# A change to a kernel

A Trainium2 kernel in raw Bass. Each change is traced through the code before it is run; then its result is given, and at the end why.

## The inputs

From the reference program:

~~~python
kernel_name = 'mk_perceiver_d1_seqx_r4_9c2898'
~~~

The reference program's inputs, by name, type and shape:

~~~text
x: float32 [16, 64, 1024]
ctx_4096: float32 [16, 1024, 1024]
L0_xattn_x1_scale: float32 [1]
L0_xattn_x1_zp: float32 [1]
L0_xattn_x2_scale: float32 [1]
L0_xattn_x2_zp: float32 [1]
L0_attn_Wqkv: float32 [1024, 1088]
L0_attn_Wo: float32 [1024, 1024]
L0_ffn_weight: float32 [1024, 1024]
L0_ffn_bias: float32 [1024]
L0_ffn_gate_w: float32 [8, 1024]
L0_ffn_in_channel_scale: float32 [8, 1024]
L0_ffn_out_channel_scale: float32 [8, 1024]
~~~

## The kernel

This version passes the check below. Parts that the changes do not touch are left out, as marked.

~~~python
from contextlib import ExitStack
import numpy as np
import concourse.bass as bass
from concourse import mybir
F32 = mybir.dt.float32
F16 = mybir.dt.float16
BF16 = mybir.dt.bfloat16
U8 = mybir.dt.uint8
FP8 = mybir.dt.float8e4
I16 = mybir.dt.int16
I32 = mybir.dt.int32
ALU = mybir.AluOpType
ACT = mybir.ActivationFunctionType
AX = mybir.AxisListType
P = 128
B, S, H = 16, 64, 1024
TILES = B * S // P
NH, D = 32, 32
NQKV = NH * D + 2 * D
KT = H // P
E = 8
HALF = 512
# ... lines 23 to 31 left out
UNITS = 66
def alibi_table():
# ... lines 34 to 38 left out
    t = np.where(d[None, :, None, :] <= 0, t, np.float32(NEG_INF))
    return np.ascontiguousarray(t.reshape(P, NH // 2 * S).astype(np.float32))
def wo_rows(wo):
    halves = wo.reshape(2, 2, 2, 2, 2, D, H).transpose(3, 0, 2, 1, 4, 5, 6)
    return halves.reshape(NH * D, H)
class Step:
# ... lines 45 to 54 stand in the diff
    @staticmethod
    def stages(i):
        return {"N": i + 1 < TILES, "F": 0 <= i < TILES, "M": 1 <= i <= TILES}
    def __init__(self, i):
        self.i = i
        has = self.stages(i)
        self.next, self.front, self.middle = has["N"], has["F"], has["M"]
        self.back = i >= 2
        self.names = [n for r, n in self.order(i) if has[r]]
        self.used = sum(self.stages(k)[r] for k in range(-1, i) for r, _ in self.order(k))
    def is_step(self, *steps):
        return self.i in steps
    def bank(self, name):
        return (self.used + self.names.index(name)) % 2
    def turn(self, name):
        return (self.used + self.names.index(name)) // 2
    def last_bank(self, back):
        return (self.used + 1 + back) % 2
    def turns_before(self, bank):
        return (self.used + 1 - bank) // 2
class Chain:
    def __init__(self, e, sem):
        self.e, self.sem, self.n = e, sem, 0
    def link(self, ins):
        ins.then_inc(self.sem, 1)
        self.n += 1
        self.e.wait_ge(self.sem, self.n)
def run_steps(first_half, second_half):
    second_half(Step(-1))
    for i in range(TILES + 2):
        first_half(Step(i))
        second_half(Step(i))
# ... lines 87 to 94 stand in the diff
            return ctx.enter_context(nc.sbuf_tensor(name, shape, dt))
        def sem(name):
            return ctx.enter_context(nc.semaphore(name))
        Wqkv = [sb(f"Wqkv_{p}", [P, KT, NQKV], F16) for p in ("hi", "lo")]
        Wo_hl = sb("Wo", [P, 2, KT, H], F16)
        Wo = [Wo_hl[:, p] for p in range(2)]
        sgn = sb("sgn", [P, KT, H], FP8)
        under_wo = Wo_hl[:, :, :, :].rearrange("p a k n -> p (a k n)").bitcast(F32)
        under_sgn = sgn[:, :, :].rearrange("p k n -> p (k n)").bitcast(F32)
# ... lines 104 to 116 stand in the diff
        quant = sb("quant", [P, 4], F32)
        (qS1, qZ1, qS2, qZ2) = (quant[:, k:k + 1] for k in range(4))
# ... lines 119 to 121 left out
        ring = sb("ring", [P, RING, 2 * H], F32)
# ... lines 123 to 126 left out
        X = [sb(f"X{k}", [P, H], F32) for k in range(2)]
        XN = sb("XN", [P, H], F32)
        X2 = sb("X2", [P, H], F32)
# ... lines 130 to 134 left out
        ln2T = sb("ln2T", [P, KT, P], F32)
# ... lines 136 to 140 left out
        Pr = sb("Pr", [P, 2, NH // 2 * S], F32)
        PT = [sb(f"PT_{p}", [P, 2, HALF], F16) for p in ("hi", "lo")]
        tok = sb("tok", [P, H], F32)
        st = [sb(f"st{k}", [P, 2, 6], F32) for k in range(3)]
        small = sb("small", [P, 21], F32)
        mv = [small[:, 2 * k:2 * k + 2] for k in range(3)]
        rstd = [small[:, 6 + 2 * k:8 + 2 * k] for k in range(3)]
        rowsum = small[:, 15:17]
# ... lines 149 to 153 left out
        rT = sb("rT", [4 * E, P], F16)
        C = ctx.enter_context(nc.psum_tensor("C", [P, 2, HALF], F32))
        T = ctx.enter_context(nc.psum_tensor("T", [P, 2, HALF], F32))
        R = ctx.enter_context(nc.psum_tensor("R", [P, 4, HALF], F32))
        s_quant = sem("s_quant")
        s_const = sem("s_const")
        s_alibi = sem("s_alibi")
        s_bias = sem("s_bias")
        s_warm = sem("s_warm")
        s_ld = [sem(f"s_ld{k}") for k in range(RING)]
# ... lines 164 to 173 stand in the diff
        s_ctx = sem("s_ctx")
        s_st = [sem(f"s_st{k}") for k in range(3)]
        s_rstd = [sem(f"s_rstd{k}") for k in range(3)]
        s_a = sem("s_a")
        s_row = sem("s_row")
        s_xc = sem("s_xc")
# ... lines 180 to 202 left out
        s_Ta = sem("s_Ta")
# ... lines 204 to 226 left out
        x_v = x.rearrange("b s h -> (b s) h").rearrange("(t p) h -> t p h", p=P)
# ... lines 228 to 238 left out
        def subtract_max(e, t, h, b):
            rows = Pr[:, b, h * HALF:(h + 1) * HALF].rearrange("p (g k) -> p g k", k=S)
            e.wait_ge(s_mx, t * 4 + 2 * h + b + 1)
            e.tensor_tensor(rows, rows, mx[:, b, 8 * h:8 * h + 8].unsqueeze(2).broadcast_to([P, 8, S]),
# ... lines 243 to 250 stand in the diff
            def load_piece(slot, use, dst, src):
                at_least(e, s_rf[slot], use)
                e.dma_start(dst, src).then_inc(s_ld[slot], 16)
            def load_context(t, first, count):
                for c in range(first, first + count):
                    pair, b = divmod(c, 2)
# ... lines 257 to 275 stand in the diff
                if s.is_step(0):
                    for k in range(KT):
                        e.dma_start(wqkv_raw[k], wqkv_v[:, k, :]).then_inc(s_lw[k], 16)
                if s.is_step(1):
                    for k in range(KT // 2):
                        load_piece(k, weight_uses("wo"), weight_piece(k), wo_v[:, 2 * k:2 * k + 2, :])
                    for k in range(KT // 2):
                        load_piece(k, weight_uses("ffn"), weight_piece(k), wt_v[:, 2 * k:2 * k + 2, :])
                    e.dma_start(bias_sb[:, :], bias.rearrange("(o n) -> o n", o=1)
# ... lines 285 to 291 stand in the diff
            chain = Chain(e, s_pool)
            link = chain.link
            e.memset(rs[:, 3:4], 0.0).then_inc(s_warm, 1)
            e.memset(bfill[:, BRING * H // 2:], BASE_PAIR).then_inc(s_fill, 1)
            for m in (ident, ident_h):
                link(e.memset(m[:, :], 0.0))
# ... lines 298 to 301 left out
            for h in range(2):
                link(e.memset(vbd[0][h * S:(h + 1) * S, :, 2 * D + h:2 * D + h + 1], 1.0))
            for k, value in enumerate((-0.5, EPS)):
                link(e.memset(consts[:, k:k + 1], value))
            e.nop().then_inc(s_init, 1)
            def inv_std(k, t):
                e.wait_ge(s_st[k], t + 1)
# ... lines 309 to 322 stand in the diff
                    subtract_max(e, s.i - 1, 1, 1)
                if s.is_step(1):
                    inv_std(1, s.i)
                for n in range(2):
                    if s.back:
# ... lines 328 to 330 left out
                            e.wait_ge(s_x2b, s.i - 1)
                        e.tensor_tensor(X2[:, cols], X2[:, cols], XL[:, cols], ALU.add).then_inc(s_y, 1)
# ... lines 333 to 339 stand in the diff
                if s.middle:
                    if s.is_step(1):
# ... lines 342 to 365 stand in the diff
                before = (t - 1) * 4 + 4 if c < 2 else (t - 1) * 4 + c // 2 + 1
                at_least(e, s_ctx, before if c < BRING else t * 4 + 1)
                e.activation(b8[:, c % BRING, :], ring[:, slot, :], ACT.Identity, scale=qR2,
                             bias=qZ2).then_inc(s_rf[slot], 1)
            def wqkv_hi(first, count):
                for k in range(first, first + count):
                    e.wait_ge(s_lw[k], 16)
                    e.activation(Wqkv[0][:, k, :], wqkv_raw[k], ACT.Identity, scale=C_W).then_inc(s_whi, 1)
            def wo_hi(k):
                e.wait_ge(s_ld[k], (weight_uses("wo") + 1) * 16)
                if k == 0:
                    e.wait_ge(s_wlo, KT)
                e.activation(Wo[0][:, 2 * k:2 * k + 2, :], weight_piece(k), ACT.Identity, scale=C_W)\
                    .then_inc(s_whi, 1)
            def sign(k):
                e.wait_ge(s_ld[k], (weight_uses("ffn") + 1) * 16)
                e.activation(sgn[:, 2 * k:2 * k + 2, :], weight_piece(k), ACT.Sign, scale=1.0,
                             saturate=False).then_inc(s_rf[k], 1)
            def exp(s, h, b):
                m = s.i - 1
                cols = slice(h * HALF, (h + 1) * HALF)
                e.wait_ge(s_sub[b], m * 2 + h + 1)
                e.activation(Pr[:, b, cols], Pr[:, b, cols], ACT.Exp).then_inc(s_exp, 1)
# ... lines 389 to 399 left out
            def pt_hi(s, h, b):
                n = (s.i - 1) * 4 + 2 * h + b
                e.wait_ge(s_PT, n + 1)
                at_least(e, s_pv, n - 1)
                hi_part(PT[0][:, b, :], T[:, s.bank(f"PT{h}{b}"), :], 1.0, s_pthi)
            def ta_hi(s, h):
                m = s.i - 1
                e.wait_ge(s_Ta, m * 2 + h + 1)
# ... lines 408 to 417 left out
            def kv_copy(s):
# ... lines 419 to 423 left out
                at_least(e, s_pv, s.i * 4)
                for b in range(2):
                    for h in range(2):
                        last = e.activation(vbd[0][h * S:(h + 1) * S, b, h * D:(h + 1) * D],
                                            C[b * S:(b + 1) * S, 0, D:2 * D], ACT.Identity, scale=dq)
                last.then_inc(s_vhi, 1)
# ... lines 430 to 437 stand in the diff
                e.wait_ge(s_qT, s.i * 2 + c + 1)
                if c == 0:
                    at_least(e, s_sc, s.i * 2)
                hi_part(qT[0][:, :, 4 * c:4 * c + 4, :].rearrange("p b g t -> p b (g t)"),
                        R[:, 2 + c, :].rearrange("p (b q) -> p b q", b=2), dq, s_qhi)
# ... lines 443 to 449 stand in the diff
                                        T[:, s.bank("Tk"), 0:P].rearrange("p (b k) -> p b k", b=2),
                                        ACT.Identity, scale=pair_sb[:, j:j + 1])
                last.then_inc(s_khi, 1)
            def t0_copy(s):
                bank = s.bank("T0")
                e.wait_ge(s_T0, s.i + 2)
                at_least(e, s_ctx, s.i * 4 + 4)
                e.activation(aT[:, :, :].rearrange("p k t -> p (k t)"), T[:, bank, :].bitcast(F16),
                             ACT.Identity).then_inc(s_free[bank], 1)
            def router_exp(s):
                m = s.i - 1
                e.wait_ge(s_nmx, m + 1)
                e.activation(rt[:, E:2 * E], rt[:, 0:E], ACT.Exp, bias=rs[:, 0:1]).then_inc(s_rexp, 1)
            def rt_copy(s):
# ... lines 464 to 466 left out
                hi_part(rT[:, :], T[0:4 * E, s.bank("rT"), :].bitcast(F16)[:, 0:P], 1.0,
                        s_free[s.bank("rT")])
            def xs_hi(s, c):
# ... lines 470 to 472 left out
                    e.wait_ge(s_qT, s.i * 2 + 2)
# ... lines 474 to 493 stand in the diff
                    conv(s.i, 6)
                if b:
                    outscale_copy(s)
                if m:
                    exp(s, 0, 0)
                    exp(s, 0, 1)
                    pt_hi(s, 0, 0)
                    pt_hi(s, 0, 1)
                if s.is_step(2):
# ... lines 503 to 560 stand in the diff
                if s.is_step(-1):
                    return entry()
                if s.is_step(0):
                    return second_half_0(s)
                if s.is_step(1):
# ... lines 566 to 572 stand in the diff
                    pt_hi(s, 1, 0)
                    pt_hi(s, 1, 1)
                if f:
                    conv(s.i, 7)
# ... lines 577 to 616 left out
        def _(e):
            chain = Chain(e, s_dve)
            link = chain.link
            def lo_part(dst, src, hi, scale, done):
                if scale == 1.0:
                    e.tensor_tensor(dst, src, hi, ALU.subtract).then_inc(done, 1)
                else:
# ... lines 624 to 630 stand in the diff
            e.wait_ge(s_prep, 1)
            link(e.reciprocal(qR1, qS1))
            link(e.tensor_scalar(zi32[:, :], qZ1, 0.0, 255.0, ALU.max, ALU.min))
            link(e.tensor_copy(qZi, zi32[:, :]))
            link(e.tensor_tensor(qF, qZi, qZ1, ALU.subtract))
            link(e.tensor_scalar(zflag[:, :], qF, 0.0, None, ALU.not_equal))
# ... lines 637 to 642 left out
            e.tensor_copy(zfrac[:, 2, :], qT2.broadcast_to([P, S])).then_inc(s_prep, 1)
            e.wait_ge(s_prep, 2)
            def wqkv_lo(first, count):
                for k in range(first, first + count):
                    e.wait_ge(s_whi, k + 1)
                    lo_part(Wqkv[1][:, k, :], wqkv_raw[k], Wqkv[0][:, k, :], C_W, s_wlo)
            def wo_lo(first, count):
                for k in range(first, first + count):
# ... lines 651 to 660 stand in the diff
                for h in halves:
                    half_stats(k, src, h)
                e.sem_inc(s_step, 1)
                e.bn_aggr(mv[k][:, :], st[k][:, :, :].rearrange("p a s -> p (a s)")).then_inc(s_st[k], 1)
            def norm(k, t, src, ins_done):
                e.wait_ge(s_rstd[k], t + 1)
# ... lines 667 to 691 stand in the diff
                e.wait_ge(s_xc, s.i + 1)
                e.scalar_tensor_tensor(src[:, :], C[:, :, :].rearrange("p a n -> p (a n)"), qS12,
                                       src[:, :], ALU.mult, ALU.add).then_inc(s_x1, 1)
                e.wait_ge(s_x1, s.i + 1)
                stats(1, src)
            def norm1(s):
                if s.back:
                    e.wait_ge(s_y, (s.i - 1) * 2)
                norm(1, s.i, X[s.i % 2], lambda ins: ins.then_inc(s_xl1, 1))
            def t1_lo(s, c):
                bank = s.bank(f"T1{c}")
                e.wait_ge(s_t1hi, s.i * 2 + c + 1)
                sl = slice(4 * c, 4 * c + 4)
                lo_part(T16[1][:, sl, :].rearrange("p k t -> p (k t)"), T[:, bank, :],
                        T16[0][:, sl, :].rearrange("p k t -> p (k t)"), C_LN, s_free[bank])
# ... lines 707 to 729 left out
            def scores_in(t, h, b):
                e.wait_ge(s_sc, t * 2 + b + 1)
                if t == 0:
                    e.wait_ge(s_alibi, 16)
                at_least(e, s_PT, t * 4)
                cols = slice(h * HALF, (h + 1) * HALF)
                e.scalar_tensor_tensor(Pr[:, b, cols], R[:, 2 * b + h, :], SCALE, alibi_sb[:, cols],
                                       ALU.mult, ALU.add).then_inc(s_stt, 1)
            def row_max(t, h, b):
                e.wait_ge(s_stt, t * 4 + 2 * h + b + 1)
                e.tensor_reduce(mx[:, b, 8 * h:8 * h + 8], Pr[:, b, h * HALF:(h + 1) * HALF]
                                .rearrange("p (g k) -> p g k", k=S), AX.X, ALU.max).then_inc(s_mx, 1)
            def pt_lo(s, h, b):
                bank = s.bank(f"PT{h}{b}")
                e.wait_ge(s_pthi, (s.i - 1) * 4 + 2 * h + b + 1)
                lo_part(PT[1][:, b, :], T[:, bank, :], PT[0][:, b, :], 1.0, s_free[bank])
            def attn_rows(s, h, b):
                n = (s.i - 1) * 4 + 2 * h + b
                e.wait_ge(s_pv, n + 1)
                at_least(e, s_an, n)
                u = R[:, 2 * b + h, 0:4 * UNITS].rearrange("p (u w) -> p u w", w=UNITS)
                link(e.reciprocal(rcp[:, :, :], u[:, :, 2 * D:UNITS]))
                o = tok[:, (2 * b + h) * 256:(2 * b + h + 1) * 256]
                e.tensor_tensor(o.rearrange("p (u h d) -> p u h d", u=4, h=2),
                                u[:, :, 0:2 * D].rearrange("p u (h d) -> p u h d", h=2),
                                rcp[:, :, :].unsqueeze(3).broadcast_to([P, 4, 2, D]),
                                ALU.mult).then_inc(s_an, 1)
            def ta_lo(s, h):
                bank = s.bank(f"Ta{h}")
                e.wait_ge(s_tahi, (s.i - 1) * 2 + h + 1)
                for b in range(2):
                    last = e.scalar_tensor_tensor(
                        attT_half(1, h)[:, b, :, :],
                        T[:, bank, b * 256:(b + 1) * 256].rearrange("p (g t) -> p g t", t=S),
                        C_ATT, attT_half(0, h)[:, b, :, :], ALU.mult, ALU.subtract)
                last.then_inc(s_free[bank], 1)
            def x2(s, n):
                m = s.i - 1
# ... lines 768 to 775 stand in the diff
                e.wait_ge(s_x2, m * 2 + n + 1)
                if n == 0:
                    half_stats(2, X2, 0)
                else:
                    stats(2, X2, (1,))
            def norm2(s):
# ... lines 782 to 786 left out
                norm(2, m, X2, lambda ins: ins.then_inc(s_xl2, 1))
            def router_max(s):
                m, bank = s.i - 1, s.bank("rl")
                e.wait_ge(s_rl, m + 1)
                e.tensor_copy(rt[:, 0:E], T[:, bank, 0:E]).then_inc(s_free[bank], 1)
                e.wait_ge(s_free[bank], s.turn("rl") + 1)
                e.tensor_reduce(rs[:, 0:1], rt[:, 0:E], AX.X, ALU.max, negate=True).then_inc(s_nmx, 1)
# ... lines 794 to 804 left out
            def xs(s, c):
                m, bank, sl = s.i - 1, s.bank(f"is{c}"), slice(4 * c, 4 * c + 4)
                e.wait_ge(s_is, m * 2 + c + 1)
                rows = ln2T[:, sl, :].rearrange("p k t -> p (k t)")
# ... lines 809 to 814 left out
            def result(s, n):
# ... lines 816 to 819 left out
                e.scalar_tensor_tensor(XL[:, cols], R[:, 2 + n, :], 1.0 / C_XS, XL[:, cols],
# ... lines 821 to 826 stand in the diff
                    scores_in(s.i - 1, 1, 1)
# ... lines 828 to 842 stand in the diff
                    pt_lo(s, 1, 0)
# ... lines 844 to 889 stand in the diff
                scores_in(s.i, 0, 0)
                scores_in(s.i, 0, 1)
                router_max(s)
                router_probs(s)
                row_max(s.i, 0, 0)
                subtract_max(e, s.i, 0, 0)
# ... lines 896 to 898 left out
                xs_lo(s, 1)
# ... lines 900 to 906 stand in the diff
                    return second_half_1(s)
                if f:
                    x1(s)
                if m:
                    ta_lo(s, 1)
# ... lines 912 to 918 stand in the diff
                    t1_lo(s, 0)
                    t1_lo(s, 1)
# ... lines 921 to 924 left out
                def second_norm():
# ... lines 926 to 932 stand in the diff
                    q_lo(s, 0)
# ... lines 934 to 957 left out
        def _(e):
            e.wait_ge(s_init, 1)
            e.wait_ge(s_prep, 2)
            uneven = e.alloc_register("uneven")
            e.reg_load(uneven, zflag[0:1, 0:1])
            low, high = range(KT // 2), range(KT // 2, KT)
# ... lines 964 to 975 left out
            def t0(s):
                bank = bank_for(s, "T0")
                e.wait_ge(s_a, s.i + 2)
                rows = a16[:, :].rearrange("p (c k) -> p k c", k=KT)
                for k in range(KT):
                    last = e.transpose(T[:, bank, :].bitcast(F16)[:, k * P:(k + 1) * P],
                                       rows[:, k, :], ident_h[:, :])
                last.then_inc(s_T0, 1)
            def context(t, pair, s=None):
# ... lines 985 to 997 left out
                def rows(k):
# ... lines 999 to 1004 left out
                products(1, rows(1), False, pair == 3).then_inc(s_ctx, 1)
# ... lines 1006 to 1010 left out
            def t1(s):
                e.wait_ge(s_xl1, s.i + 1)
                for c in range(2):
                    transposes(s, f"T1{c}", [XL[:, k * P:(k + 1) * P] for k in range(4 * c, 4 * c + 4)],
                               s_T1)
# ... lines 1016 to 1027 left out
            def query(s, n, ks=range(KT)):
                if n == 0 and k_low(ks):
                    at_least(e, s_an, s.i * 4)
                for k in ks:
                    rows = [t[:, k, :].rearrange("p (b t) -> p b t", b=2) for t in T16]
                    for g in range(4):
                        dst = R[:, 2 + n, :].rearrange("p (b g t) -> p g b t", b=2, t=S)[:, g]
# ... lines 1035 to 1046 left out
            def scores(s, b):
# ... lines 1048 to 1051 left out
                for pair in range(4):
                    for x, y in ((0, 0), (0, 1), (1, 0)):
                        for r in range(2):
                            rows = slice(64 * r, 64 * r + 64)
# ... lines 1056 to 1067 left out
            def pv(s, h, b):
# ... lines 1069 to 1078 left out
                for n in range(4):
                    dst = R[:, 2 * b + h, n * UNITS:(n + 1) * UNITS]
# ... lines 1081 to 1087 left out
            def project(s, n, ks):
# ... lines 1089 to 1094 left out
                for k in ks:
                    if s.is_step(1) and n == 0:
                        e.wait_ge(s_rf[k // 2], weight_uses("wo") + 1)
# ... lines 1098 to 1116 left out
            def router_t(s):
                bank = bank_for(s, "rT")
                e.wait_ge(s_rst, s.i)
                e.transpose(T[0:4 * E, bank, :].bitcast(F16)[:, 0:P],
                            rstack[:, :, :].rearrange("p a e -> p (a e)"), ident_h[:, :])\
                    .then_inc(s_rT, 1)
            def inscale(s, c):
                bank = bank_for(s, f"is{c}")
# ... lines 1125 to 1131 stand in the diff
                                    start=True, stop=True)
# ... lines 1133 to 1144 left out
            def ffn(s, n, ks):
                for k in ks:
                    for part in range(2):
                        last = e.matmul(R[:, 2 + n, :], T16[part][:, k, :],
                                        sgn[:, k, n * HALF:(n + 1) * HALF],
# ... lines 1150 to 1169 stand in the diff
                    context(s.i, 2)
                if b:
                    outscale(s, 0)
                    ffn(s, 0, low)
# ... lines 1174 to 1198 left out
            def entry(s):
                t0(s)
                context(s.i + 1, 0, s)
                context(s.i + 1, 1)
            def second_half_0(s):
                t1(s)
                for k in range(KT):
# ... lines 1206 to 1215 stand in the diff
                kv(s)
                ta(s, 0)
                query(s, 0)
# ... lines 1219 to 1225 stand in the diff
                project(s, 1, high)
                scores(s, 0)
# ... lines 1228 to 1238 stand in the diff
                    return entry(s)
                if s.is_step(0):
                    return second_half_0(s)
                if s.is_step(1):
# ... lines 1243 to 1270 left out
                if n:
                    context(s.i + 1, 1)
                if m:
                    inscale(s, 1)
                if f:
# ... lines 1276 to 1296 stand in the diff
            for n, a in arrays.items()]
    out = nc.dram_tensor("out", (B, S, H), F32, kind="ExternalOutput").ap()
    build(nc, *args, out)
    r = run_bass_kernel_spmd(nc, [arrays], core_ids=[0])
    return r.results[0]["out"]
~~~

## The check

Each version is built for the chip and then run in the instruction-level simulator with its race detector on. The run must end, and the outputs must be finite and agree with the reference within bounds. A version can fail by a data race, a semaphore race, a deadlock, NaN or inf, wrong values, a read of memory that it has not written, or a refusal by the build. The simulator fills memory that was never written with NaN and refuses most reads of bytes that still belong to an earlier tile.

## Change 1, to the kernel above

~~~diff
--- before.py
+++ after.py
@@ -45,10 +45,10 @@
     T_ORDER = [("M", "PT00"), ("M", "PT01"), ("M", "PT10"), ("M", "PT11"), ("M", "Ta0"), ("M", "Ta1"),
                ("F", "T10"), ("F", "T11"), ("M", "T20"), ("M", "T21"), ("F", "Tk"), ("M", "rl"),
                ("N", "T0"), ("M", "rT"), ("M", "is0"), ("M", "is1")]
+    T_ORDER_0 = [("N", "T0"), ("F", "T10"), ("F", "T11"), ("F", "Tk")]
     T_ORDER_1 = [("M", "PT00"), ("M", "PT01"), ("M", "PT10"), ("M", "PT11"), ("F", "T10"), ("F", "T11"),
-                 ("M", "Ta0"), ("M", "Ta1"), ("F", "Tk"), ("N", "T0"), ("M", "T20"), ("M", "T21"),
-                 ("M", "rl"), ("M", "rT"), ("M", "is0"), ("M", "is1")]
-    T_ORDER_0 = [("F", "T10"), ("F", "T11"), ("N", "T0"), ("F", "Tk")]
+                 ("M", "Ta0"), ("M", "Ta1"), ("F", "Tk"), ("M", "T20"), ("M", "T21"),
+                 ("M", "rl"), ("N", "T0"), ("M", "rT"), ("M", "is0"), ("M", "is1")]
     @classmethod
     def order(cls, i):
         return {0: cls.T_ORDER_0, 1: cls.T_ORDER_1}.get(i, cls.T_ORDER)
@@ -87,8 +87,7 @@
 def at_least(e, sem, value):
     if value > 0:
         e.wait_ge(sem, value)
-def build(nc, x, context, s1_in, z1_in, s2_in, z2_in, wqkv, wo, w_t, bias, gate_t, in_scale,
-          out_scale, alibi, part_mask, pair_mask, out):
+def build(nc, x, context, wqkv, wo, w_t, bias, quant_in, small_in, scales_in, alibi, out):
     ctx = ExitStack()
     with ctx:
         def sb(name, shape, dt):
@@ -104,13 +103,13 @@
         wqkv_raw = [under_wo[:, k * NQKV:(k + 1) * NQKV] for k in range(KT - 1)] + [under_sgn[:, 0:NQKV]]
         alibi_sb = sb("alibi_sb", [P, NH // 2 * S], F32)
         bias_sb = sb("bias_sb", [P, H], F32)
-        gate_sb = sb("gate_sb", [P, KT, E], F32)
-        insc = sb("insc", [4 * E, H], F16)
-        outsc = sb("outsc", [4 * E, H], F16)
+        small_sb = sb("small_sb", [P, 4 + KT * E], F32)
+        gate_sb = small_sb[:, 4:].rearrange("p (k e) -> p k e", e=E)
+        mask_sb, pair_sb = small_sb[0:4 * E, 0:2], small_sb[:, 2:4]
+        scales = sb("scales", [4 * E, 2, H], F16)
+        insc, outsc = scales[:, 0, :], scales[:, 1, :]
         ident = sb("ident", [P, P], F32)
         ident_h = sb("ident_h", [P, P], F16)
-        mask_sb = sb("mask_sb", [4 * E, 2], F32)
-        pair_sb = sb("pair_sb", [P, 2], F32)
         zfrac = sb("zfrac", [P, 3, S], BF16)
         zflag = sb("zflag", [P, 1], I32)
         consts = sb("consts", [P, 2], F32)
@@ -164,10 +163,10 @@
         s_rf = [sem(f"s_rf{k}") for k in range(RING)]
         s_lw = [sem(f"s_lw{k}") for k in range(KT)]
         s_x = sem("s_x")
+        s_xa = sem("s_xa")
         s_out = sem("s_out")
         s_init = sem("s_init")
         s_prep = sem("s_prep")
-        s_prepa = sem("s_prepa")
         s_whi = sem("s_whi")
         s_wlo = sem("s_wlo")
         s_fill = sem("s_fill")
@@ -243,8 +242,7 @@
                             ALU.subtract).then_inc(s_sub[b], 1)
         def attT_half(part, h):
             return attT[part][:, 4 * h:4 * h + 4, :].rearrange("p g (b t) -> p b g t", b=2)
-        in_raw = X2[0:4 * E, :]
-        out_raw = ln2T[0:4 * E, :, :].rearrange("p k t -> p (k t)")
+        scales_raw = Pr[0:4 * E, :, :]
         block = ctx.enter_context(nc.Block())
         @block.sync
         def _(e):
@@ -257,19 +255,15 @@
                     src = ctx_v[t * 2 + b:t * 2 + b + 1, :, pair * 2 * H:(pair + 1) * 2 * H]
                     load_piece(c % RING, uses(t, c), ring[:, c % RING, :],
                                src.rearrange("o p n -> (o p) n"))
-            def load_constants():
-                for dst, src in ((mask_sb[:, :], part_mask), (pair_sb[:, :], pair_mask),
-                                 (gate_sb[:, :, :], gate_t.rearrange("(k p) e -> p k e", p=P))):
-                    e.dma_start(dst, src).then_inc(s_const, 16)
-                for dst, src in ((in_raw, in_scale), (out_raw, out_scale)):
-                    for k in range(4):
-                        e.dma_start(dst[k * E:(k + 1) * E, :], src).then_inc(s_const, 16)
+            e.dma_start(quant[:, :], quant_in).then_inc(s_quant, 16)
             def first_half(s):
                 if not s.front:
                     return
                 load_context(s.i, 0, 4)
                 if s.is_step(0):
-                    load_constants()
+                    e.dma_start(X[1][:, :], x_v[1]).then_inc(s_xa, 16)
+                    e.dma_start(small_sb[:, :], small_in).then_inc(s_const, 16)
+                    e.dma_start(scales_raw, scales_in).then_inc(s_const, 16)
                 if s.is_step(1):
                     e.dma_start(alibi_sb[:, :], alibi).then_inc(s_alibi, 16)
                 load_context(s.i, 4, 4)
@@ -285,7 +279,6 @@
                                 .broadcast_to([P, H])).then_inc(s_bias, 16)
             run_steps(first_half, lambda s: None)
             e.wait_ge(s_out, 16 * TILES)
-        SMALL_CONST = 16 * (3 + 8)
         dq = 1.0 / (C_W * C_LN)
         @block.gpsimd
         def _(e):
@@ -309,14 +302,10 @@
                 link(e.tensor_tensor(rstd[k][:, 0:1], mv[k][:, 1:2], consts[:, 1:2], ALU.add))
                 e.tensor_tensor(rstd[k][:, 1:2], rstd[k][:, 0:1], consts[:, 0:1], ALU.pow)\
                     .then_inc(s_rstd[k], 1)
-            def prepare_scales(k):
-                raw, sc = ((in_raw, insc), (out_raw, outsc))[k]
-                e.wait_ge(s_prepa, k + 1)
-                high, low = (mask_sb[:, n:n + 1].broadcast_to([4 * E, H]) for n in range(2))
-                link(e.tensor_tensor(raw, raw, sc[:, :], ALU.subtract))
-                link(e.tensor_tensor(raw, raw, low, ALU.mult))
-                link(e.tensor_tensor(sc[:, :], sc[:, :], high, ALU.mult))
-                e.tensor_tensor(sc[:, :], sc[:, :], raw, ALU.add).then_inc(s_prep, 1)
+            def with_row_sum(t, src):
+                e.wait_ge(s_row, t + 1)
+                e.tensor_tensor(X[t % 2][:, :], src[:, :], rowsum[:, 1:2].broadcast_to([P, H]), ALU.add)\
+                    .then_inc(s_xc, 1)
             def first_half(s):
                 if s.middle:
                     subtract_max(e, s.i - 1, 0, 1)
@@ -333,7 +322,9 @@
             def second_half(s):
                 if s.front and not s.is_step(1):
                     inv_std(1, s.i)
-                if s.next:
+                if s.is_step(-1):
+                    inv_std(0, 0)
+                elif s.next and not s.is_step(0):
                     inv_std(0, s.i + 1)
                 if s.middle:
                     inv_std(2, s.i - 1)
@@ -342,24 +333,21 @@
                         e.wait_ge(s_bias, 16)
                     e.wait_ge(s_xl2, s.i)
                     e.tensor_tensor(X2[:, :], X2[:, :], bias_sb[:, :], ALU.add).then_inc(s_x2b, 1)
-                if s.next:
-                    e.wait_ge(s_row, s.i + 2)
+                if s.is_step(-1):
+                    with_row_sum(0, X[0])
+                    inv_std(0, 1)
+                    with_row_sum(1, X[1])
+                elif s.next and not s.is_step(0):
                     at_least(e, s_x2, s.i * 2)
-                    e.tensor_tensor(X[(s.i + 1) % 2][:, :], XN[:, :],
-                                    rowsum[:, 1:2].broadcast_to([P, H]), ALU.add)\
-                        .then_inc(s_xc, 1)
-                if s.is_step(-1):
-                    prepare_scales(0)
-                    prepare_scales(1)
+                    with_row_sum(s.i + 1, XN)
             run_steps(first_half, second_half)
         @block.scalar
         def _(e):
             def hi_part(dst, src, scale, done):
                 e.activation(dst, src, ACT.Identity, scale=scale).then_inc(done, 1)
-            def load_x(s):
-                at_least(e, s_xc, s.i + 1)
-                e.dma_start(XN[:, :], x_v[s.i + 1:s.i + 2].rearrange("o p h -> (o p) h"))\
-                    .then_inc(s_x, 16)
+            def load_x(t):
+                e.wait_ge(s_xc, t)
+                e.dma_start(XN[:, :], x_v[t]).then_inc(s_x, 16)
             def conv(t, c):
                 slot, use = c % RING, uses(t, c)
                 e.wait_ge(s_ld[slot], (use + 1) * 16)
@@ -430,8 +418,6 @@
             def t2_copy(s, c):
                 m = s.i - 1
                 e.wait_ge(s_T2, m * 2 + c + 1)
-                if s.is_step(1) and c == 0:
-                    e.wait_ge(s_prep, 4)
                 hi_part(ln2T[:, 4 * c:4 * c + 4, :].rearrange("p k t -> p (k t)"),
                         T[:, s.bank(f"T2{c}"), :], 1.0, s_free[s.bank(f"T2{c}")])
             def q_hi(s, c):
@@ -443,7 +429,7 @@
             def k_hi(s):
                 e.wait_ge(s_Tk, s.i + 1)
                 if s.is_step(0):
-                    e.wait_ge(s_const, SMALL_CONST)
+                    e.wait_ge(s_const, 32)
                 at_least(e, s_sc, s.i * 2)
                 for j in range(2):
                     last = e.activation(kbd[0][:, :, j * S:(j + 1) * S],
@@ -474,20 +460,23 @@
                 if c == 0 and not s.front:
                     e.wait_ge(s_ffn, m * 2)
                 hi_part(T16[0][:, 4 * c:4 * c + 4, :], ln2T[:, 4 * c:4 * c + 4, :], 1.0, s_xshi)
-            for n, scalar in enumerate((s1_in, z1_in, s2_in, z2_in)):
-                e.dma_start(quant[:, n:n + 1], scalar.rearrange("(o c) -> o c", o=1).broadcast_to([P, 1]))\
-                    .then_inc(s_quant, 16)
-            load_x(Step(-1))
+            e.dma_start(X[0][:, :], x_v[0]).then_inc(s_xa, 16)
             e.wait_ge(s_warm, 1)
             e.wait_ge(s_fill, 2)
             e.activation(rs[:, 2:3], rs[:, 3:4], ACT.Identity)
             e.wait_ge(s_prep, 1)
+            def first_half_1(s):
+                conv(s.i, 6)
+                exp(s, 0, 0)
+                exp(s, 0, 1)
+                pt_hi(s, 0, 0)
+                pt_hi(s, 0, 1)
+                conv(s.i, 7)
             def first_half(s):
                 f, m, b = s.front, s.middle, s.back
                 if s.is_step(1):
-                    conv(s.i, 6)
-                    conv(s.i, 7)
-                elif s.is_step(2):
+                    return first_half_1(s)
+                if s.is_step(2):
                     conv(s.i, 4)
                     conv(s.i, 5)
                 elif f:
@@ -503,58 +492,60 @@
                     conv(s.i, 6)
             def entry():
                 s = Step(-1)
-                conv(s.i + 1, 0)
-                conv(s.i + 1, 1)
-                conv(s.i + 1, 2)
+                conv(0, 0)
+                conv(0, 1)
+                conv(0, 2)
                 t0_copy(s)
-                conv(s.i + 1, 3)
-                conv(s.i + 1, 4)
-                conv(s.i + 1, 5)
+                conv(0, 3)
+                conv(0, 4)
+                conv(0, 5)
             def second_half_0(s):
-                load_x(s)
-                conv(s.i, 7)
-                wqkv_hi(0, 3)
+                conv(0, 7)
+                wqkv_hi(0, 2)
+                t0_copy(s)
+                wqkv_hi(2, 2)
                 t1_hi(s, 0)
                 t1_hi(s, 1)
-                wqkv_hi(3, 5)
+                wqkv_hi(4, 4)
                 for c in range(4):
-                    conv(s.i + 1, c)
+                    conv(1, c)
                 kv_copy(s)
                 q_hi(s, 0)
                 q_hi(s, 1)
                 k_hi(s)
-                t0_copy(s)
-                conv(s.i + 1, 4)
-                conv(s.i + 1, 5)
+                conv(1, 4)
+                conv(1, 5)
             def second_half_1(s):
-                load_x(s)
+                load_x(2)
                 exp(s, 1, 0)
                 exp(s, 1, 1)
                 pt_hi(s, 1, 0)
                 pt_hi(s, 1, 1)
+                wo_hi(0)
                 t1_hi(s, 0)
                 t1_hi(s, 1)
-                wo_hi(0)
+                wo_hi(1)
                 kv_copy(s)
                 ta_hi(s, 0)
+                wo_hi(2)
                 ta_hi(s, 1)
-                wo_hi(1)
-                wo_hi(2)
+                wo_hi(3)
                 q_hi(s, 0)
                 k_hi(s)
-                wo_hi(3)
+                sign(0)
+                sign(1)
                 q_hi(s, 1)
-                for k in range(4):
-                    sign(k)
-                t0_copy(s)
+                sign(2)
+                sign(3)
+                conv(2, 0)
                 t2_copy(s, 0)
                 t2_copy(s, 1)
-                conv(s.i + 1, 0)
+                conv(2, 1)
                 router_exp(s)
-                conv(s.i + 1, 1)
+                t0_copy(s)
                 rt_copy(s)
-                conv(s.i + 1, 2)
-                conv(s.i + 1, 3)
+                conv(2, 2)
+                conv(2, 3)
                 xs_hi(s, 0)
                 xs_hi(s, 1)
             def second_half(s):
@@ -566,7 +557,7 @@
                     return second_half_1(s)
                 f, m, b, n = s.front, s.middle, s.back, s.next
                 if n:
-                    load_x(s)
+                    load_x(s.i + 1)
                 if m:
                     exp(s, 1, 0)
                     exp(s, 1, 1)
@@ -624,7 +615,7 @@
                     e.scalar_tensor_tensor(dst, src, scale, hi, ALU.mult, ALU.subtract)\
                         .then_inc(done, 1)
             e.memset(bfill[:, 0:BRING * H // 2], BASE_PAIR).then_inc(s_fill, 1)
-            e.wait_ge(s_quant, 4 * 16)
+            e.wait_ge(s_quant, 16)
             link(e.reciprocal(qR2, qS2))
             link(e.tensor_scalar(qZ2s, qZ2, BASE, None, ALU.add))
             e.tensor_tensor(qS12, qS1, qS2, ALU.mult).then_inc(s_prep, 1)
@@ -651,10 +642,14 @@
                     e.wait_ge(s_whi, KT + k + 1)
                     hi, lo = (w[:, 2 * k:2 * k + 2, :] for w in Wo)
                     lo_part(lo, weight_piece(k), hi, C_W, s_rf[k])
-            def prepare_scales():
-                e.wait_ge(s_const, SMALL_CONST)
-                e.tensor_copy(insc[:, :], in_raw).then_inc(s_prepa, 1)
-                e.tensor_copy(outsc[:, :], out_raw).then_inc(s_prepa, 1)
+            def scales_hi():
+                e.wait_ge(s_const, 32)
+                link(e.tensor_copy(scales[:, :, :], scales_raw))
+                link(e.tensor_tensor(scales_raw, scales_raw, scales[:, :, :], ALU.subtract))
+            def scales_by_part():
+                link(e.tensor_scalar(scales_raw, scales_raw, mask_sb[:, 1:2], None, ALU.mult))
+                e.scalar_tensor_tensor(scales[:, :, :], scales[:, :, :], mask_sb[:, 0:1], scales_raw,
+                                       ALU.mult, ALU.add).then_inc(s_prep, 1)
             def half_stats(k, src, h):
                 link(e.bn_stats(st[k][:, h, :], src[:, h * HALF:(h + 1) * HALF]))
             def stats(k, src, halves=(0, 1)):
@@ -667,25 +662,30 @@
                 ins = e.tensor_scalar(XL[:, :], src[:, :], mv[k][:, 0:1], rstd[k][:, 1:2],
                                       ALU.subtract, ALU.mult)
                 ins_done(ins)
-            def norm0(s, between=lambda: None):
-                t = s.i + 1
-                if s.middle:
-                    e.wait_ge(s_Ta, s.i * 2)
+            def norm0(t, between=lambda: None):
+                if t > 1:
+                    e.wait_ge(s_Ta, (t - 1) * 2)
                 e.wait_ge(s_rstd[0], t + 1)
-                link(e.tensor_scalar(tok[:, :], XN[:, :], mv[0][:, 0:1], rstd[0][:, 1:2],
+                link(e.tensor_scalar(tok[:, :], x_in(t)[:, :], mv[0][:, 0:1], rstd[0][:, 1:2],
                                      ALU.subtract, ALU.mult))
                 between()
                 at_least(e, s_T0, t)
                 link(e.tensor_scalar(aq, tok[:, :], qR1, qZ1, ALU.mult, ALU.add))
                 link(e.tensor_scalar(aq, aq, 0.0, 255.0, ALU.max, ALU.min))
+                at_least(e, s_xc, t)
                 e.tensor_scalar(a16[:, :], aq, qZi, None, ALU.subtract, ALU.add,
                                 accum_out=rowsum[:, 0:1]).then_inc(s_a, 1)
                 e.wait_ge(s_a, t + 1)
                 e.tensor_scalar(rowsum[:, 1:2], rowsum[:, 0:1], qKf, qC, ALU.add, ALU.mult)\
                     .then_inc(s_row, 1)
-            def stats0(s):
-                e.wait_ge(s_x, (s.i + 2) * 16)
-                stats(0, XN)
+            def x_in(t):
+                return X[t] if t < 2 else XN
+            def stats0(t):
+                if t < 2:
+                    e.wait_ge(s_xa, 32)
+                else:
+                    e.wait_ge(s_x, (t - 1) * 16)
+                stats(0, x_in(t))
             def x1(s):
                 src = X[s.i % 2]
                 e.wait_ge(s_ctx, s.i * 4 + 4)
@@ -768,8 +768,6 @@
                 src = X[(s.i - 1) % 2]
                 e.wait_ge(s_wo, m * 2 + n + 1)
                 at_least(e, s_out, m * 16)
-                if s.is_step(1) and n == 0:
-                    e.wait_ge(s_prep, 3)
                 cols = slice(n * HALF, (n + 1) * HALF)
                 e.scalar_tensor_tensor(X2[:, cols], R[:, n, :], 1.0 / (C_W * C_ATT), src[:, cols],
                                        ALU.mult, ALU.add).then_inc(s_x2, 1)
@@ -821,6 +819,8 @@
                                        ALU.mult, ALU.mult).then_inc(s_fe, 1)
             def first_half(s):
                 f, m, b = s.front, s.middle, s.back
+                if s.is_step(1):
+                    return first_half_1(s)
                 if m:
                     scores_in(s.i - 1, 1, 0)
                     row_max(s.i - 1, 0, 1)
@@ -828,15 +828,11 @@
                     row_max(s.i - 1, 1, 0)
                     subtract_max(e, s.i - 1, 1, 0)
                     row_max(s.i - 1, 1, 1)
-                if s.is_step(1):
-                    x1(s)
                 if m:
                     pt_lo(s, 0, 0)
                     pt_lo(s, 0, 1)
                 if b:
                     result(s, 0)
-                if s.is_step(1):
-                    norm1(s)
                 if m:
                     attn_rows(s, 0, 0)
                     attn_rows(s, 0, 1)
@@ -844,46 +840,64 @@
                     pt_lo(s, 1, 1)
                 if b:
                     result(s, 1)
-                if s.is_step(1):
-                    t1_lo(s, 0)
-                    t1_lo(s, 1)
-                elif m:
+                if m:
                     ta_lo(s, 0)
-                if m:
                     attn_rows(s, 1, 0)
                     attn_rows(s, 1, 1)
-            def entry(s):
-                stats0(s)
-                norm0(s)
-                prepare_scales()
+            def entry():
+                stats0(0)
+                norm0(0)
+                stats0(1)
+                scales_hi()
+                norm0(1)
+                scales_by_part()
             def second_half_0(s):
                 x1(s)
                 norm1(s)
-                wqkv_lo(0, 2)
+                wqkv_lo(0, 1)
                 t1_lo(s, 0)
                 t1_lo(s, 1)
-                wqkv_lo(2, 6)
-                stats0(s)
-                norm0(s)
+                wqkv_lo(1, 7)
                 v_lo(s)
                 q_lo(s, 0)
                 q_lo(s, 1)
                 k_lo(s)
-                scores_in(s.i, 0, 0)
-                scores_in(s.i, 0, 1)
-                row_max(s.i, 0, 0)
-                subtract_max(e, s.i, 0, 0)
+                scores_in(0, 0, 0)
+                scores_in(0, 0, 1)
+                row_max(0, 0, 0)
+                subtract_max(e, 0, 0, 0)
+            def first_half_1(s):
+                row_max(0, 0, 1)
+                scores_in(0, 1, 0)
+                row_max(0, 1, 0)
+                subtract_max(e, 0, 1, 0)
+                scores_in(0, 1, 1)
+                row_max(0, 1, 1)
+                pt_lo(s, 0, 0)
+                pt_lo(s, 0, 1)
+                attn_rows(s, 0, 0)
+                attn_rows(s, 0, 1)
+                pt_lo(s, 1, 0)
+                pt_lo(s, 1, 1)
+                x1(s)
+                attn_rows(s, 1, 0)
+                attn_rows(s, 1, 1)
+                norm1(s)
+                wo_lo(0, 1)
+                t1_lo(s, 0)
+                t1_lo(s, 1)
             def second_half_1(s):
                 v_lo(s)
                 ta_lo(s, 0)
+                wo_lo(1, 1)
                 ta_lo(s, 1)
-                wo_lo(0, 2)
+                wo_lo(2, 1)
                 q_lo(s, 0)
                 k_lo(s)
-                wo_lo(2, 2)
+                wo_lo(3, 1)
                 q_lo(s, 1)
-                stats0(s)
-                norm0(s)
+                stats0(2)
+                norm0(2)
                 x2(s, 0)
                 x2(s, 1)
                 norm2(s)
@@ -900,7 +914,7 @@
             def second_half(s):
                 f, m, n = s.front, s.middle, s.next
                 if s.is_step(-1):
-                    return entry(s)
+                    return entry()
                 if s.is_step(0):
                     return second_half_0(s)
                 if s.is_step(1):
@@ -912,7 +926,7 @@
                 if f:
                     norm1(s)
                 if n:
-                    stats0(s)
+                    stats0(s.i + 1)
                 if m:
                     x2(s, 0)
                 if f:
@@ -926,7 +940,7 @@
                     if m:
                         norm2(s)
                 if n:
-                    norm0(s, second_norm)
+                    norm0(s.i + 1, second_norm)
                 else:
                     second_norm()
                 if f:
@@ -1125,7 +1139,7 @@
                 if c == 0:
                     emptied(s, "rT")
                     if s.is_step(1):
-                        e.wait_ge(s_prep, 4)
+                        e.wait_ge(s_prep, 3)
                 for k in range(4):
                     at = (4 * c + k) * P
                     last = e.matmul(T[:, bank, k * P:(k + 1) * P], insc[:, at:at + P], rT[:, :],
@@ -1150,20 +1164,26 @@
                                         start=k == 0 and part == 0, stop=k == KT - 1 and part == 1)
                 if k == KT - 1:
                     last.then_inc(s_ffn, 1)
+            def first_half_0(s):
+                context(0, 2)
+                t0(s)
+                context(0, 3)
             def first_half_1(s):
-                context(s.i, 2)
+                context(1, 2)
                 pt(s, 0, 0)
                 pt(s, 0, 1)
-                context(s.i, 3)
                 pv(s, 0, 0)
                 pv(s, 0, 1)
+                context(1, 3)
                 pt(s, 1, 0)
                 pt(s, 1, 1)
-                t1(s)
                 pv(s, 1, 0)
                 pv(s, 1, 1)
+                t1(s)
             def first_half(s):
                 f, m, b = s.front, s.middle, s.back
+                if s.is_step(0):
+                    return first_half_0(s)
                 if s.is_step(1):
                     return first_half_1(s)
                 if f:
@@ -1206,10 +1226,9 @@
                     kv(s, [k])
                     query(s, 0, [k])
                     query(s, 1, [k])
-                t0(s)
                 tk(s)
-                context(s.i + 1, 0, s)
-                context(s.i + 1, 1)
+                context(1, 0, s)
+                context(1, 1)
                 scores(s, 0)
                 scores(s, 1)
             def second_half_1(s):
@@ -1219,7 +1238,6 @@
                 ta(s, 1)
                 tk(s)
                 query(s, 1)
-                t0(s)
                 project(s, 0, low)
                 project(s, 1, low)
                 project(s, 0, high)
@@ -1228,11 +1246,12 @@
                 scores(s, 1)
                 t2(s)
                 router(s)
+                t0(s)
                 router_t(s)
                 inscale(s, 0)
                 inscale(s, 1)
-                context(s.i + 1, 0, s)
-                context(s.i + 1, 1)
+                context(2, 0, s)
+                context(2, 1)
             def second_half(s):
                 f, m, n = s.front, s.middle, s.next
                 if s.is_step(-1):
@@ -1276,21 +1295,29 @@
                     scores(s, 0)
                     scores(s, 1)
             run_steps(first_half, second_half)
-_INS = ["x", "ctx_4096", "L0_xattn_x1_scale", "L0_xattn_x1_zp", "L0_xattn_x2_scale",
-        "L0_xattn_x2_zp", "L0_attn_Wqkv", "L0_attn_Wo", "L0_ffn_weight", "L0_ffn_bias",
-        "L0_ffn_gate_w", "L0_ffn_in_channel_scale", "L0_ffn_out_channel_scale"]
+_INS = ["x", "ctx_4096", "L0_attn_Wqkv", "L0_attn_Wo", "L0_ffn_weight", "L0_ffn_bias"]
+_SCALARS = ["L0_xattn_x1_scale", "L0_xattn_x1_zp", "L0_xattn_x2_scale", "L0_xattn_x2_zp"]
+def small_table(gate_w):
+    t = np.zeros((P, 4 + KT * E), np.float32)
+    rows = np.arange(P)
+    t[:4 * E, 0] = rows[:4 * E] // E % 2 == 0
+    t[:4 * E, 1] = rows[:4 * E] // E % 2 == 1
+    t[:, 2] = rows // D % 2 == 0
+    t[:, 3] = rows // D % 2 == 1
+    t[:, 4:] = gate_w.T.reshape(KT, P, E).transpose(1, 0, 2).reshape(P, KT * E)
+    return t
 def kernel(**inputs):
     import concourse.bacc as bacc
     from concourse.bass_utils import run_bass_kernel_spmd
     arrays = {n: np.asarray(inputs[n]) for n in _INS}
-    for n in ("L0_ffn_weight", "L0_ffn_gate_w"):
-        arrays[n] = arrays[n].T
+    arrays["L0_ffn_weight"] = arrays["L0_ffn_weight"].T
     arrays["L0_attn_Wo"] = wo_rows(arrays["L0_attn_Wo"])
+    quant = np.concatenate([np.asarray(inputs[n]).reshape(1) for n in _SCALARS])
+    arrays["quant_in"] = np.tile(quant[None, :], (P, 1))
+    arrays["small_in"] = small_table(np.asarray(inputs["L0_ffn_gate_w"]))
+    scales = [np.asarray(inputs[n]) for n in ("L0_ffn_in_channel_scale", "L0_ffn_out_channel_scale")]
+    arrays["scales_in"] = np.tile(np.stack(scales, axis=1), (4, 1, 1))
     arrays["alibi"] = alibi_table()
-    high = (np.arange(4 * E) // E % 2 == 0).astype(np.float32)
-    arrays["part_mask"] = np.stack([high, 1 - high], axis=1)
-    first = (np.arange(P) // D % 2 == 0).astype(np.float32)
-    arrays["pair_mask"] = np.stack([first, 1 - first], axis=1)
     arrays = {n: np.ascontiguousarray(a) for n, a in arrays.items()}
     nc = bacc.Bacc("TRN2", target_bir_lowering=False, num_devices=1)
     args = [nc.dram_tensor(n, a.shape, mybir.dt.from_np(a.dtype), kind="ExternalInput").ap()
~~~

### Trace

1. The hunks in order:
   - `T_ORDER_0` becomes T0, T10, T11, Tk. In `T_ORDER_1`, T0 moves to index 12.
   - `build` takes ten inputs plus `out`.
   - `small_sb` packs mask, pair and gate; `scales` packs `insc` and `outsc`.
   - `s_xa` is added and `s_prepa` removed.
   - `scales_raw` lies over `Pr[0:32]`, where the raw scales lay over X2 and ln2T.
   - Sync loads quant, X[1], small and scales.
   - Pool loses `prepare_scales`. It handles tiles 0 and 1 in step -1 through `with_row_sum`.
   - Act: `load_x(t)` by tile, a new `first_half_1`, reordered `second_half_0/1`, and the `s_prep` wait of `t2_copy` removed.
   - DVE: `scales_hi`, `scales_by_part`, `norm0(t)`, `stats0(t)` and a new `first_half_1`; the wait in `x2` is removed.
   - PE: `first_half_0`, t0 moved, and the inscale wait 4 becomes 3.
   - Host: packed tables.

2. Host order. `arrays` gets x, ctx, Wqkv, Wo, ffn_weight, bias, quant_in, small_in, scales_in, alibi, which matches `build(nc, x, context, wqkv, wo, w_t, bias, quant_in, small_in, scales_in, alibi, out)`. quant is [128,4]. small is [128,68], as `[P, 4 + KT * E]` with KT=8 and E=8. scales stacks two [8,1024] tables on axis 1 and tiles them to [32,2,1024]; `Pr` is [128,2,16*64=1024], so `scales_raw` fits. The gate reshape gives p,k,e from `gate_w.T`, the old layout. SBUF does not grow: 16+256 bytes stay 272, and two 2048-byte tables become one of 4096.

3. T banks. Step -1 holds T0 only: bank 0, turn 0. Step 0 has used=1: T0 bank 1 turn 0, T10 bank 0 turn 1, T11 bank 1 turn 1, Tk bank 0 turn 2. Step 1 has used=5: PT00 bank 1, T10 index 4, T0 index 12 on bank 1, rT bank 0, is0 bank 1, is1 bank 0. PE issues T0 in `first_half_0`, then `t1`, then `tk`, matching the new order. In step 1 it runs pt four times, t1, ta, tk, t2, router, t0, router_t and inscale, again matching. Each step's item count is unchanged, so later banks keep their numbers.

4. Entry on DVE and Pool. Does `norm0(1)` deadlock on `at_least(e, s_xc, t)`? DVE runs stats0(0), norm0(0) (s_row=1), stats0(1) (s_st[0]=2), scales_hi, norm0(1). Pool runs inv_std(0,0), with_row_sum(0) waiting s_row 1 and giving s_xc=1, inv_std(0,1) waiting s_st[0] 2, then with_row_sum(1) waiting s_row 2. No wait points backward, so both proceed.

5. Is the in-place write of X[0] by Pool a race with DVE reads? The bn_stats and the first tensor_scalar of norm0(0) are linked before `s_row`, which `with_row_sum` awaits. X[1] is the same. rowsum[:,1:2] is rewritten by norm0(1) only after s_xc 1, when Pool has read it. The DMAs into X[0] and X[1] share `s_xa`, but the only wait is 32, the full total, which the Trainium skill's DMA page says means everything has landed.

6. XN. `load_x(2)` in step 1 waits s_xc 2, then adds 16 to s_x; `stats0(2)` waits (2-1)*16=16. `load_x(3)` in step 2 waits s_xc 3, after with_row_sum(2) has read XN. Tile 7 is loaded in step 6 and waited at 96, the sixth DMA. with_row_sum(2) writes X[0] after s_x2 ≥ 2, so x2 has read it.

7. Scales. `scales_hi` waits s_const 32, the two DMAs' total. Copy, subtract and mask multiply are linked; the final op reads `scales` and `scales_raw` and gives s_prep 3. The operands are SBUF tensors with [32,1] fp32 scalars on partitions 0 to 31, legal for VectorE. The values equal high*mask0 + low*mask1 as before. inscale waits 3, and s_prep has no later increment shown. The dropped waits in `x2` and `t2_copy` guarded X2 and ln2T, which no longer hold scales.

8. Is Pr overwritten too early? The first new write is `scores_in(0,0,0)`, on the same engine. The final scales op increments s_prep with no DVE wait, but x1, with `e.wait_ge(s_x1, ...)`, and linked bn_stats lie between. The VectorE queue is strict FIFO by the PSUM page, and a next op not held may start earlier only while the pipe drains; a whole completed x1 stands after the read. DVE's own wait on `s_x1`, which a later op of that queue increments, closes it, and so do the linked bn_stats. Whether `aq` or `a16` overlies Pr is decided in left-out lines.

9. Step 0 flow. PE: context(0,2), t0 waiting s_a 2 (from entry), context(0,3). Act: conv(0,6), conv(0,7), wqkv_hi twice, t0_copy waiting s_T0 2 and s_ctx 4. context(0,3) needs only earlier convs, and aT is overwritten only after its last matmul. T11 waits for bank 1 to be freed by t0_copy, which precedes `t1_hi` on Act. DVE's `wqkv_lo(0,1)` needs s_whi 1, given before t0_copy. Tk waits for T10, freed by t1_lo. No cycle forms.

10. Step 1 first half. s_stt and s_mx count 1,2,3,4 in the order (0,0),(0,1),(1,0),(1,1), as the DVE order produces. exp(0,1) waits on Pool's subtract after s_mx 2. PE runs pt00, pt01, pv00, pv01, then context(1,3), which needs conv(1,7); Act runs that after pt_hi(0,1), whose transposes PE has already issued. DVE's attn(0,*) needs pv 1 and 2. pt_lo(1,*) needs Act's exp(1,*), after load_x(2), whose s_xc 2 came from entry. x1 needs s_ctx 8, on PE before pt(1,0). norm1 needs Pool's inv_std(1,1), which follows its subtract(1,1), released by s_mx 4. It moves.

11. Step 1 second half. Act: wo_hi(0), t1_hi, wo_hi(1), kv_copy, ta_hi(0), wo_hi(2), ta_hi(1), wo_hi(3), q_hi(0), k_hi, sign(0), sign(1), q_hi(1), sign(2), sign(3). DVE: wo_lo(0), t1_lo, v_lo, ta_lo(0), wo_lo(1), ta_lo(1), wo_lo(2), q_lo(0), k_lo, wo_lo(3), q_lo(1). Could sign(1) block what wo_lo(1) needs? wo_lo(1) needs wo_hi(1), earlier on Act. sign(3) needs wo_lo(3), which needs k_lo and so k_hi, also earlier. conv(2,0) needs sign(0)'s release and s_ctx 8. Ring reuse follows s_ld and s_rf in turn.

12. Tail of step 1. norm0(2) gives s_a 3 before x2. t0 on bank 1 waits for T21, copied by t2_copy. Act then runs router_exp, t0_copy, rt_copy. is0 waits for T0 freed and is1 for rT freed, both in Act's order. `s_free` increments from Act and DVE on one bank are separated by the turn waits of PE.

13. Remaining new reads. k_hi waits s_const 32 before reading `pair_sb`. The router reads gate_sb downstream of that through s_khi; the exact waits of `tk` and `scores` are left out, but their structure is unchanged.

14. Weighing: no shown line yields a race, cycle or bad value. The riskiest new access is the scale staging in Pr, closed by s_const 32, the links and DVE's wait on `s_x1` before `scores_in`; next is in-place X[0] and X[1], closed by s_row. The residual risk is aliasing in left-out lines. The forecast is a pass.

Verdict before the run: it passes the check (chance of passing: 86 in 100).

### Result

The version passed the check.

## Why change 1 passed

A near version deadlocked:

~~~text
DeadlockException: Deadlock detected!
simulate(): machine quiescent with 29 timeline(s) still parked — deadlock:
  core 0 I-1234: parked on SemWait { wait: SyncWait { sync_type: semaphore, id: 100, ant_name: Some("s_quant"), wait_mode: sem_ge_imm, wait_value: Some(64), wait_reg: None }, receive_overhead_ns: 7 }
  core 0 I-237: parked on SemWait { wait: SyncWait { sync_type: semaphore, id: 130, ant_name: Some("s_st0"), wait_mode: sem_ge_imm, wait_value: Some(1), wait_reg: None }, receive_overhead_ns: 35 }
[cut]
~~~

From that version to this one:

~~~diff
--- before.py
+++ after.py
@@ -616,5 +616,5 @@
                         .then_inc(done, 1)
             e.memset(bfill[:, 0:BRING * H // 2], BASE_PAIR).then_inc(s_fill, 1)
-            e.wait_ge(s_quant, 4 * 16)
+            e.wait_ge(s_quant, 16)
             link(e.reciprocal(qR2, qS2))
             link(e.tensor_scalar(qZ2s, qZ2, BASE, None, ALU.add))
~~~

What the near version got wrong was the semaphore count for the four quantisation scalars. The earlier kernel loaded them from Act with four DMAs, one per scalar, each adding 16 to `s_quant`, so DVE waited for `4 * 16`, which is 64. This version packs them on the host into `quant_in` and sync issues one DMA, `e.dma_start(quant[:, :], quant_in).then_inc(s_quant, 16)`. The semaphore can therefore reach 16 and no more. The line that keeps the version right is `e.wait_ge(s_quant, 16)`, ahead of every DVE op that reads `quant`.

The near version kept `e.wait_ge(s_quant, 4 * 16)`. Its message shows I-1234 parked on `s_quant` with `wait_value: Some(64)`; that is the DVE queue, since the DVE wait is the only line that differs and without it the run ends. DVE then never reaches `stats0(0)`, so `s_st[0]` stays 0, and I-237, likely Pool in `inv_std(0, 0)`, is parked on `s_st0` at 1.

The rule comes from the code and the message: a wait must not exceed the sum of the increments issued. The Trainium skill's DMA page adds that only the full 16 of a DMA means that all of its data has landed, so 16 is also enough.

On a chip. No chip run of this version is shown, and a pass in the simulator leaves that open.

The trace in hindsight. The forecast was right. The decisive count was not made, however: step 1 notes that sync loads quant, and step 4 starts the DVE sequence at `stats0(0)` without asking whether DVE gets past its opening wait on `s_quant`. The same recount was made for `s_xa` (32), `s_const` (32) and `s_x` (16 to 96), and those numbers hold. Step 13 rested on left-out waits, and step 8 left the placement of `aq` and `a16` open. The simulator pass settles that neither fails this check.

To carry over. When several DMAs on one semaphore are merged into one, add up the increments that the new code issues and compare the sum with every wait on that semaphore, including waits at the head of another engine's queue.
